# A change to a kernel

A Trainium2 kernel in raw Bass for eight cores. Each change is traced through the code before it is run; then its result is given, and at the end why.

## The inputs

From the reference program:

~~~python
kernel_name = 'mk_prb_d1_jaxref_1024_2ffdf8'
def setup_inputs(seed: int = 0):
    np.random.seed(seed)
    _w = jnp.asarray
    def _L0_attn_setup():
        import jax, jax.numpy as jnp
        import numpy as np
        D_MODEL = 1024
        D_STATE = 128
        D_CONV = 4
        EXPAND = 2
        HEADDIM = 64
        D_INNER = EXPAND * D_MODEL
        NHEADS = D_INNER // HEADDIM
        CONV_DIM = D_INNER + 2 * D_STATE
        D_IN_PROJ = 2 * D_INNER + 2 * D_STATE + NHEADS
        EPS = 1e-05
        B, L = (2, 4096)
        key = jax.random.key(seed)
        ks = jax.random.split(key, 8)
        return {'x': jax.random.normal(ks[0], (B, L, D_MODEL), dtype=jnp.float32), 'in_proj_w': jax.random.normal(ks[1], (D_MODEL, D_IN_PROJ), dtype=jnp.float32) * 0.02, 'conv_w': jax.random.normal(ks[2], (D_CONV, CONV_DIM), dtype=jnp.float32) * 0.2, 'conv_b': jnp.zeros((CONV_DIM,), dtype=jnp.float32), 'norm_w': jnp.ones((D_INNER,), dtype=jnp.float32), 'out_proj_w': jax.random.normal(ks[3], (D_INNER, D_MODEL), dtype=jnp.float32) * 0.02, 'dt_bias': jax.random.normal(ks[4], (NHEADS,), dtype=jnp.float32) * 0.1, 'A_log': jax.random.normal(ks[5], (NHEADS,), dtype=jnp.float32) * 0.1, 'D': jnp.ones((NHEADS,), dtype=jnp.float32)}
    _L0_attn_in = _L0_attn_setup()
    def _L0_ffn_setup():
        import jax, jax.numpy as jnp
        import numpy as np
        NUM_EXPERTS = 8
        TOP_K = 2
        N_EMBD = 1024
        B, T = (4, 2048)
        key = jax.random.key(seed)
        k_x, k_g, k_e = jax.random.split(key, 3)
        x = jax.random.normal(k_x, (B, T, N_EMBD), dtype=jnp.float32)
        scale = 1.0 / np.sqrt(N_EMBD)
        gate_w = jax.random.uniform(k_g, (NUM_EXPERTS, N_EMBD), dtype=jnp.float32, minval=-scale, maxval=scale)
        expert_w = jax.random.uniform(k_e, (NUM_EXPERTS, N_EMBD, N_EMBD), dtype=jnp.float32, minval=-scale, maxval=scale)
        return {'x': x, 'gate_w': gate_w, 'expert_w': expert_w}
    _L0_ffn_in = _L0_ffn_setup()
    _d = {
        "L0_attn_x": _L0_attn_in["x"],
        "L0_attn_in_proj_w": _L0_attn_in["in_proj_w"],
        "L0_attn_conv_w": _L0_attn_in["conv_w"],
        "L0_attn_conv_b": _L0_attn_in["conv_b"],
        "L0_attn_norm_w": _L0_attn_in["norm_w"],
        "L0_attn_out_proj_w": _L0_attn_in["out_proj_w"],
        "L0_attn_dt_bias": _L0_attn_in["dt_bias"],
        "L0_attn_A_log": _L0_attn_in["A_log"],
        "L0_attn_D": _L0_attn_in["D"],
        "L0_ffn_gate_w": _L0_ffn_in["gate_w"],
        "L0_ffn_expert_w": _L0_ffn_in["expert_w"],
    }
    _x0 = _d["L0_attn_x"]
    _d["L0_attn_x"] = jax.random.normal(jax.random.fold_in(jax.random.key(seed), 1), (8, 2048, 1024), dtype=_x0.dtype)
    del _x0
    return _d
~~~

## The kernel

This version passes the check below. Parts that the changes do not touch are left out, as marked.

~~~python
import numpy as np
import ml_dtypes
import concourse.bass as bass
import concourse.mybir as mybir
from concourse.bass_utils import run_bass_kernel_spmd
from contextlib import ExitStack
F32 = mybir.dt.float32
BF16 = mybir.dt.bfloat16
U32 = mybir.dt.uint32
I32 = mybir.dt.int32
BF = ml_dtypes.bfloat16
AF = mybir.ActivationFunctionType
ALU = mybir.AluOpType
AX = mybir.AxisListType
L = 2048
D = 1024
DI = 2048
NH = 32
HP = 64
NCH = 16
NK = 8
NE = 8
NSLOT = 39
# ... lines 24 to 27 left out
XT_AFTER = [25, 27, 29, 31]
NXU = 36
# ... lines 30 to 35 stand in the diff
C_DTB = 106
C_ALOG = 138
# ... lines 38 to 48 left out
C_END = 771
B_ID = 0
B_LTS = 128
B_ONE = 256
# ... lines 53 to 59 left out
class Ring:
# ... lines 61 to 63 left out
    def add(self, key):
        self.of[key] = self.n
        self.n += 1
def transpose_uses():
    r = Ring()
# ... lines 69 to 80 stand in the diff
        if s in G_AFTER:
            r.add(("g", G_AFTER.index(s)))
        if s in BT_AFTER:
            r.add(("bt", BT_AFTER.index(s)))
        if s in XT_AFTER:
            r.add(("xt", XT_AFTER.index(s)))
    return r
def build_nc():
# ... lines 89 to 93 left out
    di("x", [L, D], F32)
    di("wx", [18, 128, NK * 128], F32)
    di("wz", [4, 128, NK * 512], F32)
    di("wdg", [128, NK * 40], F32)
    di("wo", [16, 128, D], F32)
    di("we", [NE, 128, NK * D], F32)
    di("cf", [128, C_END], F32)
    di("cb", [128, B_END], BF16)
    out = nc.dram_tensor("out", [L, D], F32, kind="ExternalOutput").ap()
    xnd = nc.dram_tensor("xnd", [L, D], BF16, kind="Internal").ap()
    ysd = nc.dram_tensor("ysd", [NSLOT * 128, D], BF16, kind="Internal").ap()
    sxd = nc.dram_tensor("sxd", [DI, L], BF16, kind="Internal").ap()
    szd = nc.dram_tensor("szd", [NCH, 128, DI], BF16, kind="Internal").ap()
    tp = transpose_uses()
    with ExitStack() as top:
        E = top.enter_context
        def sem(name):
            return E(nc.semaphore(name))
        cf_ld = sem("cf_ld")
        id_ld = sem("id_ld")
        cb_ld = sem("cb_ld")
# ... lines 115 to 120 stand in the diff
        rstd = sem("rstd")
        nbias = sem("nbias")
# ... lines 123 to 133 left out
        sx_st = [sem("sx_st%d" % i) for i in range(4)]
        bt_tr = sem("bt_tr")
# ... lines 136 to 142 stand in the diff
        dt_sp = sem("dt_sp")
        dt_a = sem("dt_a")
        seg_mm = sem("seg_mm")
# ... lines 146 to 148 left out
        top_dlt = sem("top_dlt")
        top_exp = sem("top_exp")
# ... lines 151 to 165 left out
        e_mm = sem("e_mm")
# ... lines 167 to 169 left out
        wo_cast = sem("wo_cast")
        xf_ld = [sem("xf_ld%d" % i) for i in range(3)]
        x_tr = sem("x_tr")
# ... lines 173 to 196 left out
        def at(name, cols, dt, off):
            return nc.alloc_sbuf_tensor_at(name, [128, cols], dt, offset=off)
        o = base
        CF = at("CF", C_END, F32, o)
        o += C_END * 4 + 56
        o = (o + 63) // 64 * 64
        CB = at("CB", B_END, BF16, o)
# ... lines 204 to 244 left out
        BGO = o
# ... lines 246 to 248 left out
        ZST = [at("ZST%d" % i, 512, BF16, BGO + 6144 + i * 1024)
               for i in range(2)]
        o += L * 4
        XNO = o
        XN = at("XN", NK * L, BF16, XNO)
# ... lines 254 to 280 left out
        ANEG = at("ANEG", NH, F32, r + 1792)
# ... lines 282 to 287 left out
        DLT = at("DLT", NCH, F32, r + 1472)
# ... lines 289 to 304 left out
        HOTP = [at("HOTP%d" % i, D, BF16, room(3, 5 + i)) for i in range(2)]
        HOTV = [at("HOTV%d" % i, 8 * 200, BF16, room(1 + i, 5))
                for i in range(2)]
        p = o
# ... lines 309 to 314 stand in the diff
        p += 16384
        XB = [at("XB%d" % i, 1028, BF16, p + i * 2080) for i in range(2)]
# ... lines 317 to 322 left out
        ZST += [at("ZST%d" % i, 512, BF16, p + (i - 2) * 1024)
# ... lines 324 to 340 left out
        XF = rooms("XF", 3, 2 * DI, BF16, [WZO])
        SX = rooms("SX", 2, DI, BF16, SXO)
        SZ = rooms("SZ", 3, DI, BF16)
        DTX = rooms("DTX", 2, DI, BF16, [DTXO, XSTO])
        XD = rooms("XD", 2, DI, BF16)
        XC = rooms("XC", NXC, D, F32)
        U = rooms("U", NXC, D, BF16)
        S = rooms("S", 2, DI, BF16)
        YB, T1, T2, SQJ = [rooms(n, 1, DI, BF16)[0]
# ... lines 350 to 353 left out
        PA = E(nc.psum_tensor([128, 2048], F32))
        PT = E(nc.psum_tensor([128, 1024], F32))
        PZ = E(nc.psum_tensor([128, 1024], F32))
        PTB = PT[:].bitcast(BF16)
        ident = CB[:, B_ID:B_ID + 128]
        def v3(ap, a):
            return ap.rearrange("p (a b) -> p a b", a=a)
# ... lines 361 to 371 left out
        def read_out(key):
# ... lines 373 to 377 left out
            if kind == "rank":
# ... lines 379 to 394 left out
        def wt_of(ft):
            return ft % NWT, ft // NWT + 1
# ... lines 397 to 407 stand in the diff
                return BFM[:, half * D:(half + 1) * D]
            if ft == 1:
                return CFM[:, half * D:(half + 1) * D]
            return SXF[sx_no[n] % 4][:]
        def prog_sync(e):
# ... lines 413 to 421 left out
                            in_=SXF[m % 4][:]).then_inc(sx_st[m % 4], 16)
            def store_z(u):
# ... lines 424 to 430 stand in the diff
                for u in range(NZU - 4, NZU):
                    z_stored(e, u)
            def store_tokens(c):
                e.wait_ge(xn_act, c + 1)
                e.dma_start(out=xnd[c * 128:(c + 1) * 128, :], in_=XNT[c][:]
                            ).then_inc(xnd_st, 16)
# ... lines 437 to 439 left out
            for c in range(1, NCH):
                tokens(c)
# ... lines 442 to 452 stand in the diff
            for u in range(z_after(NXU - 1), NZU):
                store_z(u)
            def out_weights(kt):
                if kt == 0:
                    e.wait_ge(z_mm, NZU)
                if kt >= 2:
                    e.wait_ge(wo_cast, kt - 1)
                e.dma_start(out=WOS[kt % 2][:], in_=d["wo"][kt]
                            ).then_inc(wo_ld[kt % 2], 16)
            def slot_out(s):
                b = s % 2
# ... lines 464 to 484 stand in the diff
                if c == 0:
                    e.wait_ge(e_mm, NSLOT)
                if c >= 3:
                    e.wait_ge(gate, c - 2)
                e.dma_start(out=SZ[b][:], in_=szd[c]).then_inc(sz_ld[b], 16)
# ... lines 490 to 500 left out
            def last_out():
                c = NCH - 1
                b = c % NXC
                for j in range(2):
                    sl = slice(j * 512, j * 512 + 512)
                    e.wait_ge(fin, NCH + j)
                    e.dma_start(out=out[c * 128:(c + 1) * 128, sl],
                                in_=XC[b][:, sl]).then_inc(out_st[b], 16)
# ... lines 509 to 533 stand in the diff
            for b in range(NXC):
                extra = 1 if b == (NCH - 1) % NXC else 0
                e.wait_ge(out_st[b], 16 * ((NCH - 1 - b) // NXC + 1 + extra))
        def prog_gpsimd(e):
            def proj_weights(ft):
                b, nth = wt_of(ft)
                if ft >= NWT:
                    e.wait_ge(xh_mm, 2 * (ft - NWT) + 2)
                e.dma_start(out=WT[b][:], in_=d["wx"][ft]
                            ).then_inc(wt_ld[b], 16)
# ... lines 544 to 551 stand in the diff
                            ).then_inc(we_ld, 16)
            def expert(i):
                for k in range(NK):
                    expert_row(i, k)
            def rstd_of(c):
                e.wait_ge(ln_st, c + 1)
                e.tensor_scalar(RSTD[:, c:c + 1], MV[:, 2 * c + 1:2 * c + 2],
                                EPS, None, ALU.add).then_inc(rstd, 1)
# ... lines 560 to 580 left out
            e.memset(HALO[:], 0.0).then_inc(zero, 1)
            e.memset(MHALF[:], -0.5).then_inc(mhalf, 1)
# ... lines 583 to 595 stand in the diff
                    proj_weights(0)
                if c == 12:
# ... lines 598 to 609 stand in the diff
                if n % 2 == 0 and NWT <= n // 2 + 3 < 18:
                    proj_weights(n // 2 + 3)
                if n == 3:
# ... lines 613 to 631 stand in the diff
                    slot_in(0)
                    slot_in(1)
            for s in range(2, NSLOT):
# ... lines 635 to 646 left out
            def add_second(c):
                b = c % NXC
                e.wait_ge(y1_ld[b], 16 * (c // NXC + 1))
                e.indirect_dma_start(
# ... lines 651 to 653 left out
                    compute_op=ALU.add).then_inc(y2_add[b], 16)
# ... lines 655 to 657 left out
            for c in range(NCH):
                e.wait_ge(ssq, c + 1)
                e.tensor_scalar(RMS[:, c:c + 1], SS[:, c:c + 1], EPS, None,
                                ALU.add).then_inc(ms_eps, 1)
# ... lines 662 to 668 left out
        def prog_tensor(e):
            def xn_transpose(c):
                e.wait_ge(xn_act, c + 1)
                if c == 0:
                    e.wait_ge(id_ld, 16)
                tp_wait(e, ("xn", c))
                dst = tpb(("xn", c), True)
                for k in range(NK):
                    li = e.transpose(dst[:, k * 128:(k + 1) * 128],
                                     XNT[c][:, k * 128:(k + 1) * 128], ident)
                li.then_inc(xn_tr, 1)
            def dt_gate(c):
                e.wait_ge(xn_ev, c + 1)
                if c == 0:
                    e.wait_ge(wdg_ld, 16)
                o_ = 1024 + c // 8 * 512 + c % 8 * 40
                dst = PA[:, o_:o_ + 40]
                for k in range(NK):
                    li = e.matmul(dst, XN[:, k * L + c * 128:
                                          k * L + (c + 1) * 128],
                                  WDG[:, k * 40:(k + 1) * 40],
                                  start=(k == 0), stop=(k == NK - 1))
                li.then_inc(dl_mm, 1)
            def x_proj(n):
# ... lines 693 to 698 stand in the diff
                    e.wait_ge(acc0, n - 1)
                for k in range(NK):
                    for j in range(2):
                        li = e.matmul(
                            PA[:, (n % 2) * 1024 + j * 512:
                               (n % 2) * 1024 + (j + 1) * 512],
                            WT[b][:, k * 128:(k + 1) * 128],
                            XN[:, k * L + half * D + j * 512:
                               k * L + half * D + (j + 1) * 512],
                            start=(k == 0), stop=(k == NK - 1))
# ... lines 709 to 725 stand in the diff
                e.matmul(tpb(("seg", 0)), CF[:, C_MSEG:C_MSEG + 128], DTA[:],
                         start=True, stop=True).then_inc(seg_mm, 1)
                tp_wait(e, ("seg", 1))
                dst = tpb(("seg", 1))
                e.matmul(dst[:, 0:480], CF[:, C_MAFT:C_MAFT + 128],
                         DTA[:, 0:480], start=True, stop=False)
                e.matmul(dst[:, 0:480], CF[:, C_MMID:C_MMID + 128],
                         DTA[:, 32:512], start=False, stop=True
                         ).then_inc(seg_mm, 1)
            def ranks():
                e.wait_ge(cb_ld, 16)
                e.wait_ge(sel, 1)
                tp_wait(e, ("rank", 0))
                dst = tpb(("rank", 0))
                e.matmul(dst[:, 0:128], CB[:, B_LTS:B_LTS + 128], MSUM[:],
                         start=True, stop=False)
                for c in range(NCH - 1):
                    m = NCH - 1 - c
                    e.matmul(v3(dst[:, (c + 1) * 8:128], m),
                             CB[:, B_ONE:B_ONE + 128],
                             mid(MSUM[:, c * 8:(c + 1) * 8], m, 8),
                             start=False, stop=(c == NCH - 2))
                for c in range(NCH):
                    li = e.matmul(dst[:, 128:136], CB[:, B_ONE:B_ONE + 128],
                                  MSUM[:, c * 8:(c + 1) * 8],
                                  start=(c == 0), stop=(c == NCH - 1))
                li.then_inc(rank_mm, 1)
            def slot_ids(g):
                if g == 0:
                    tp_wait(e, ("ids", 0))
                dst = tpb(("ids", 0))[:, 0:200]
                e.wait_ge(hot, g + 1)
                for i in range(8):
                    li = e.matmul(dst, HOTP[g % 2][:, i * 128:(i + 1) * 128],
                                  HOTV[g % 2][:, i * 200:(i + 1) * 200],
# ... lines 761 to 788 stand in the diff
                for j in range(4):
                    c = 4 * q4 + j
                    li = e.matmul(dst[:, j * 128:(j + 1) * 128],
# ... lines 792 to 794 left out
                li.then_inc(g_mm, 1)
            def b_transpose(i):
                tp_wait(e, ("bt", i))
                dst = tpb(("bt", i), True)
                for j in range(8):
                    c = 8 * i + j
                    li = e.transpose(dst[:, j * 128:(j + 1) * 128],
                                     BFM[:, c * 128:(c + 1) * 128], ident)
# ... lines 803 to 809 stand in the diff
                else:
                    if c == 2:
                        e.wait_ge(st_ev, NSLOT)
# ... lines 813 to 816 left out
                for j in range(8):
                    o_ = (h * 8 + j) * 256 + c % 2 * 128
                    li = e.transpose(dst[:, j * 128:(j + 1) * 128],
                                     XF[b][:, o_:o_ + 128], ident)
                li.then_inc(x_tr, 1)
            def slot_transpose(s):
# ... lines 823 to 825 left out
                for k in range(NK):
                    li = e.transpose(dst[:, k * 128:(k + 1) * 128],
                                     XST[s % 3][:, k * 128:(k + 1) * 128],
                                     ident)
                li.then_inc(st_tr, 1)
            def slot_expert(s):
                if s == 0:
                    e.wait_ge(we_ld, 16 * NK * NE)
# ... lines 834 to 843 left out
                for k in range(NK):
                    for j in range(2):
                        li = e.matmul(
# ... lines 847 to 857 left out
                li.then_inc(e_mm, 1)
# ... lines 859 to 873 left out
            def p_half(c, h):
                e.wait_ge(dtx, c + 1)
                if c == 0 and h == 0:
                    e.wait_ge(e_ev, NSLOT)
# ... lines 878 to 880 left out
                for j in range(2):
                    if c > 0:
                        o_ = h * 1024 + j * 512
# ... lines 884 to 886 left out
                for j in range(2):
                    o_ = h * 1024 + j * 512
                    li = e.matmul(PA[:, j * 512:(j + 1) * 512],
# ... lines 890 to 892 left out
                li.then_inc(p_mm, 1)
            def y_half(c, h):
# ... lines 895 to 897 left out
                if c == 0 and h == 0:
                    e.wait_ge(dtx, 1)
                    e.wait_ge(e_ev, NSLOT - 1)
# ... lines 901 to 903 left out
                for j in range(2):
                    if c > 0:
                        o_ = h * 1024 + j * 512
# ... lines 907 to 910 left out
                for j in range(2):
                    o_ = h * 1024 + j * 512
                    li = e.matmul(PA[:, 1024 + j * 512:1536 + j * 512],
# ... lines 914 to 916 left out
                li.then_inc(y_mm, 1)
            def y_transpose(c):
# ... lines 919 to 922 left out
                for k in range(16):
                    li = e.transpose(PTB[:, k * 128:(k + 1) * 128],
                                     GG[c % 2][:, k * 128:(k + 1) * 128],
                                     ident)
                    if k % 8 == 7:
                        li.then_inc(yt_tr, 1)
            def out_proj(c):
                if c == 0:
                    e.wait_ge(z_ev, NZU)
                    e.wait_ge(wo_cast, 16)
# ... lines 933 to 938 left out
                for k, j in order:
# ... lines 940 to 944 left out
                    li = e.matmul(PZ[:, j * 512:(j + 1) * 512],
# ... lines 946 to 949 left out
                    if c == NCH - 1 and k == 15:
                        li.then_inc(o_mm, 1)
                if c < NCH - 1:
                    li.then_inc(o_mm, 1)
# ... lines 954 to 971 left out
        def prog_scalar(e):
# ... lines 973 to 978 left out
            def x_out(n):
                ft, half = unit(n)
                b = n % 2
                ps = PA[:, b * 1024:(b + 1) * 1024]
# ... lines 983 to 995 left out
                e.activation(ACC[b][:], ps, AF.Identity,
                             scale=CF[:, C_CW + ft * 4:C_CW + ft * 4 + 1],
                             bias=CF[:, C_CB + ft:C_CB + ft + 1]
                             ).then_inc(acc0, 1)
            def x_silu(n):
# ... lines 1001 to 1003 left out
                    e.wait_ge(sx_st[m % 4], 16 * (m // 4))
                e.activation(silu_out(n), ACC[n % 2][:], AF.Silu
# ... lines 1006 to 1016 stand in the diff
                src = v3(PA[:, 1024 + h * 512:1344 + h * 512], 8)
# ... lines 1018 to 1021 left out
            e.wait_ge(zero, 1)
# ... lines 1023 to 1032 stand in the diff
            for n in range(NXU + 1):
                if n < NXU:
# ... lines 1035 to 1056 stand in the diff
                                 ).then_inc(seg_exp, 1)
                    e.wait_ge(seg_mm, 2)
                    e.activation(WST[:, 0:480], tpb(("seg", 1))[:, 0:480],
                                 AF.Exp).then_inc(wst_ev, 1)
            def out_weight(kt):
                e.wait_ge(wo_ld[kt % 2], 16 * (kt // 2 + 1))
                e.activation(WOUT[:, kt * D:(kt + 1) * D], WOS[kt % 2][:],
                             AF.Identity, scale=CF[:, C_NW + kt:C_NW + kt + 1]
                             ).then_inc(wo_cast, 1)
            def slot_t_out(s):
# ... lines 1067 to 1069 left out
                else:
                    e.wait_ge(e_mm, s - 1)
                e.copy(XTT[s % 2][:], tpb(("slot", s), True)
                       ).then_inc(st_ev, 1)
            def sx_out(c, h):
                e.wait_ge(x_tr, 2 * c + h + 1)
# ... lines 1076 to 1084 left out
            for u in range(z_after(NXU - 1), NZU):
                z_out(u)
            for s in range(NSLOT):
                if s + 1 < NSLOT:
                    slot_t_out(s + 1)
                if s + 1 in XT_AFTER:
                    i = XT_AFTER.index(s + 1)
# ... lines 1092 to 1094 left out
            def y_out(c, h):
# ... lines 1096 to 1098 left out
                e.copy(YB[:, h * 1024:(h + 1) * 1024],
                       PA[:, 1024:2048]).then_inc(yb_ev, 1)
# ... lines 1101 to 1125 left out
        def prog_vector(e):
# ... lines 1127 to 1133 left out
            def x_conv(n):
# ... lines 1135 to 1138 left out
                for t in range(1, 4):
                    if t > 1:
                        e.drain()
                    li = e.scalar_tensor_tensor(
                        ACC[b][:], XB[b][:, 4 - t:1028 - t],
                        CF[:, C_CW + ft * 4 + t:C_CW + ft * 4 + t + 1],
                        ACC[b][:], ALU.mult, ALU.add)
                li.then_inc(conv, 1)
            def xn_out(c):
                e.wait_ge(xn_tr, c + 1)
                e.tensor_copy(v3(XN[:], NK)[:, :, c * 128:(c + 1) * 128],
                              v3(tpb(("xn", c), True), NK)
                              ).then_inc(xn_ev, 1)
            def first_of(m, mask):
# ... lines 1153 to 1156 left out
                e.tensor_tensor(v3(PRI[:], NCH), v3(EQ[:], NCH),
                                mid(CF[:, C_IOTR:C_IOTR + 8], NCH, 8),
# ... lines 1159 to 1162 left out
                e.tensor_tensor(v3(mask, NCH), v3(PRI[:], NCH),
                                inner(MXP[:], NCH, 8), ALU.is_equal)
# ... lines 1165 to 1172 stand in the diff
                e.scalar_tensor_tensor(DTE[:], DTR[:], -1.0, DTR[:],
                                       ALU.mult, ALU.max).then_inc(dt_abs, 1)
            def top_two():
# ... lines 1176 to 1179 left out
                e.scalar_tensor_tensor(LG2[:], M1[:], -3e38, LOG[:],
                                       ALU.mult, ALU.add)
# ... lines 1182 to 1185 left out
                e.tensor_tensor(DLT[:], TOP2[:], TOP1[:], ALU.subtract
                                ).then_inc(top_dlt, 1)
                first_of(LG2[:], M2[:])
# ... lines 1189 to 1194 stand in the diff
                e.drain()
                e.tensor_tensor(v3(DTA[:], NCH), v3(DTF[:], NCH),
                                mid(ANEG[:], NCH, NH), ALU.mult
                                ).then_inc(dt_a, 1)
                e.wait_ge(top_exp, 1)
                e.tensor_scalar(TOP1[:], DLT[:], 1.0, None, ALU.add)
# ... lines 1201 to 1203 left out
                e.tensor_tensor(W12[:, 16:32], DLT[:], W12[:, 0:16], ALU.mult)
# ... lines 1205 to 1216 left out
            def positions():
                e.wait_ge(rank_mm, 1)
                ps = tpb(("rank", 0))
                e.tensor_copy(NCNT[:], ps[:, 128:136])
                e.drain()
                e.tensor_tensor(v3(CMP[:, 0:128], 8), inner(NCNT[:], 8, 16),
                                mid(CF[:, C_J128:C_J128 + 16], 8, 16),
                                ALU.is_gt)
                e.drain()
                e.reduce_sum(SLT[:], v3(CMP[:, 0:128], 8), axis=AX.X)
                e.drain()
                e.tensor_tensor(v3(CMP[:, 0:64], 8), mid(SLT[:], 8, 8),
                                v3(CF[:, C_LT8:C_LT8 + 64], 8), ALU.mult)
                e.drain()
                e.reduce_sum(SBAS[:], v3(CMP[:, 0:64], 8), axis=AX.X)
                e.drain()
                e.tensor_tensor(SINC[:], SBAS[:], SLT[:], ALU.add)
                e.tensor_scalar(SBAS[:], SBAS[:], 128.0, None, ALU.mult)
                e.drain()
                e.tensor_tensor(v3(POS[:], NCH), v3(ps[:, 0:128], NCH),
                                mid(SBAS[:], NCH, 8), ALU.add
                                ).then_inc(rank_ev, 1)
                e.drain()
                e.tensor_tensor(M1[:], M1[:], POS[:], ALU.mult)
                e.tensor_tensor(M2[:], M2[:], POS[:], ALU.mult)
                e.drain()
                e.reduce_sum(POSF[:, 0:16], v3(M1[:], NCH), axis=AX.X)
                e.reduce_sum(POSF[:, 16:32], v3(M2[:], NCH), axis=AX.X)
                e.drain()
                e.tensor_copy(PU1[:], POSF[:, 0:16])
                e.tensor_copy(PU2[:], POSF[:, 16:32])
                e.tensor_tensor(v3(CMP[:], 40), mid(SINC[:], 40, 8),
                                inner(CF[:, C_IOTS:C_IOTS + 40], 40, 8),
                                ALU.is_le)
                e.drain()
                e.reduce_sum(ESF[:, 0:40], v3(CMP[:], 40)[:, :, 0:7],
                             axis=AX.X)
                e.drain()
                e.tensor_scalar(ESI[:, 0:40], ESF[:, 0:40], float(D),
                                None, ALU.mult).then_inc(route, 1)
            def one_hot(g):
                i8 = slice(g * 8, (g + 1) * 8)
                e.drain()
                e.tensor_tensor(v3(CMP[:], 8), inner(POSF[:, i8], 8, 40),
                                mid(CF[:, C_J128S:C_J128S + 40], 8, 40),
                                ALU.is_ge)
                e.drain()
                e.reduce_sum(SLOT[:, i8], v3(CMP[:], 8), axis=AX.X)
                e.drain()
                e.scalar_tensor_tensor(OFFS[:, i8], SLOT[:, i8], -128.0,
                                       POSF[:, i8], ALU.mult, ALU.add)
                e.tensor_tensor(v3(HIT[:], 8), inner(SLOT[:, i8], 8, 40),
                                mid(CF[:, C_IOTS:C_IOTS + 40], 8, 40),
                                ALU.is_equal)
                if g >= 2:
                    e.wait_ge(ids_mm, g - 1)
                e.drain()
                e.tensor_tensor(v3(HOTP[g % 2][:], 8),
                                inner(OFFS[:, i8], 8, 128),
                                mid(CB[:, B_IOT:B_IOT + 128], 8, 128),
                                ALU.is_equal)
                hv = v3(HOTV[g % 2][:], 8)
                e.tensor_scalar(hv[:, :, 0:40], v3(HIT[:], 8),
                                CF[:, C_IOTP:C_IOTP + 1], None, ALU.mult)
                c0 = C_CHK + (g % 2) * 8
                e.tensor_tensor(hv[:, :, 40:80], v3(HIT[:], 8),
                                inner(CF[:, c0:c0 + 8], 8, 40), ALU.mult)
                for i, part in enumerate((WHI, WMID, WLO)):
                    li = e.tensor_tensor(
                        hv[:, :, 80 + i * 40:120 + i * 40], v3(HIT[:], 8),
                        inner(part[:, i8], 8, 40), ALU.mult)
                li.then_inc(hot, 1)
            def ids_out():
# ... lines 1290 to 1294 left out
                e.scalar_tensor_tensor(IDF[:], ps[:, 40:80], 128.0, IDF[:],
                                       ALU.mult, ALU.add)
                e.tensor_tensor(WSL[:], WSL[:], ps[:, 120:160], ALU.add)
                e.drain()
                e.tensor_copy(IDX[:], IDF[:]).then_inc(ids_ev, 1)
                e.tensor_tensor(WSL[:], WSL[:], ps[:, 160:200], ALU.add
                                ).then_inc(ids_ev, 1)
# ... lines 1302 to 1328 stand in the diff
                if q4 == 0:
                    for i in range(4):
                        e.wait_ge(sx_st[i], 16 * 8)
                    for u in range(NZU - 4, NZU):
                        z_stored(e, u)
# ... lines 1334 to 1341 left out
            def slot_out(s):
                e.wait_ge(e_mm, s + 1)
                if s >= 2:
                    e.wait_ge(ys_st[s % 2], 16 * (s // 2))
                e.tensor_scalar(YST[s % 2][:],
                                PA[:, (s % 2) * 1024:(s % 2 + 1) * 1024],
                                WSL[:, s:s + 1], None, ALU.mult
                                ).then_inc(e_ev, 1)
            def decay_x(c):
                e.wait_ge(sx_ev, 2 * c + 2)
                if c == 1:
                    e.wait_ge(st_tr, NSLOT)
                if c >= 2:
                    e.wait_ge(y_mm, 2 * (c - 1))
                e.tensor_tensor(v3(DTX[c % 2][:], HP), v3(SX[c % 2][:], HP),
                                mid(DTER[:, c * NH:(c + 1) * NH], HP, NH),
                                ALU.mult).then_inc(dtx, 1)
            def skip_x(c):
                if c == 0:
                    e.wait_ge(e_mm, NSLOT)
                e.tensor_tensor(v3(XD[c % 2][:], HP), v3(SX[c % 2][:], HP),
                                mid(DVB[:], HP, NH), ALU.mult
                                ).then_inc(xd, 1)
            def state_new(c, h):
                e.wait_ge(p_mm, 2 * c + h + 1)
                sl = slice(h * 1024, (h + 1) * 1024)
# ... lines 1368 to 1371 left out
            def decay_y(c, h):
                e.wait_ge(yb_ev, 2 * c + h + 1)
                sl = slice(h * 1024, (h + 1) * 1024)
# ... lines 1375 to 1403 left out
            def last_residual():
# ... lines 1405 to 1408 left out
                for j in range(2):
                    sl = slice(j * 512, j * 512 + 512)
# ... lines 1411 to 1458 left out
def _consts(conv_w, conv_b, norm_w, dt_bias, a_log, dvec):
    pm = _perm()
# ... lines 1461 to 1467 left out
    cf[:, C_ALOG:C_ALOG + NH] = a_log[None]
    cf[:, C_DV:C_DV + NH] = dvec[None]
# ... lines 1470 to 1472 left out
    cf[:, C_LT8:C_LT8 + 64] = (b < a).reshape(-1)
# ... lines 1474 to 1490 left out
def make_inputs(L0_attn_x, L0_attn_in_proj_w, L0_attn_conv_w, L0_attn_conv_b,
# ... lines 1492 to 1496 left out
    pm = _perm()
    wi = f32(L0_attn_in_proj_w)
    def tiles(w, n, f):
        return np.ascontiguousarray(
            w.reshape(NK, 128, n, f).transpose(2, 1, 0, 3)
            .reshape(n, 128, NK * f))
    wxbc = np.concatenate([wi[:, 2 * DI:2 * DI + 256], wi[:, DI:2 * DI][:, pm]],
# ... lines 1504 to 1514 stand in the diff
                                .reshape(16, 128, D)),
        we=np.ascontiguousarray(we.reshape(NE, NK, 128, D).transpose(0, 2, 1, 3)
                                .reshape(NE, 128, NK * D)),
# ... lines 1518 to 1525 left out
~~~

## The check

Each version is built for the chip and then run in the instruction-level simulator with its race detector on. The run must end, and the outputs must be finite and agree with the reference within bounds. A version can fail by a data race, a semaphore race, a deadlock, NaN or inf, wrong values, a read of memory that it has not written, or a refusal by the build. The simulator fills memory that was never written with NaN and refuses most reads of bytes that still belong to an earlier tile.

## Change 1, to the kernel above

~~~diff
--- before.py
+++ after.py
@@ -30,6 +30,10 @@
 NZU = 64
 NZL = 6
 NWT = 4
+N_RANK = 9
+N_SEG = 13
+HOT_AT = [15, 17, 20, 22]
+IDS_AT = [18, 20, 23, 25]
 C_CW = 0
 C_CB = 72
 C_NW = 90
@@ -69,12 +73,12 @@
     for c in range(NCH):
         r.add(("xn", c))
     for n in range(NXU):
-        if n == 11:
+        if n == N_RANK:
+            r.add(("rank", 0))
+        if n == N_SEG:
             r.add(("seg", 0))
             r.add(("seg", 1))
-        if n == 12:
-            r.add(("rank", 0))
-        if n == 15:
+        if n == IDS_AT[0]:
             r.add(("ids", 0))
     for s in range(NSLOT):
         r.add(("slot", s))
@@ -115,6 +119,7 @@
         wdg_ld = sem("wdg_ld")
         wt_ld = [sem("wt_ld%d" % i) for i in range(NWT)]
         wz_ld = [sem("wz_ld%d" % i) for i in range(2)]
+        wq_ld = [sem("wq_ld%d" % i) for i in range(4)]
         we_ld = sem("we_ld")
         x_ld = [sem("x_ld%d" % i) for i in range(NCH)]
         ln_st = sem("ln_st")
@@ -136,7 +141,7 @@
         bt_ev = sem("bt_ev")
         z_mm = sem("z_mm")
         z_ev = sem("z_ev")
-        z0_st = [sem("z0_st%d" % i) for i in range(4)]
+        z0_st = [sem("z0_st%d" % i) for i in range(8)]
         z_st = [sem("z_st%d" % i) for i in range(4)]
         a_neg = sem("a_neg")
         dt_abs = sem("dt_abs")
@@ -309,6 +314,7 @@
         XSTO = p
         XST = [at("XST%d" % i, D, BF16, p + i * 2048) for i in range(3)]
         SXF.append(at("SXF3", D, BF16, p + 4096))
+        ZSTX = [at("ZSTX%d" % i, 512, BF16, p + i * 1024) for i in range(4)]
         p += 3 * 2048
         WZO = p
         WZ = [at("WZ%d" % i, NK * 512, BF16, p + i * 8192) for i in range(2)]
@@ -397,11 +403,19 @@
         def xf_of(p):
             b = 0 if p < 2 else (p - 1) % 3
             return b, (p + 1 if p < 2 else (p - 2) // 3 + (3 if b == 0 else 1))
+        def z_buf(u):
+            if u < NCH:
+                return (ZST + ZSTX)[u % 8]
+            return ZST[u % 4]
         def z_stored(e, u):
             if u < NCH:
-                e.wait_ge(z0_st[u % 4], 16 * (u // 4 + 1))
+                e.wait_ge(z0_st[u % 8], 16 * (u // 8 + 1))
             else:
                 e.wait_ge(z_st[u % 4], 16 * ((u - NCH) // 4 + 1))
+        def z_bank(u):
+            if u == 2 or u == 3:
+                return PA[:, (u - 2) * 512:(u - 1) * 512]
+            return PZ[:, u % 2 * 512:(u % 2 + 1) * 512]
         def silu_out(n):
             ft, half = unit(n)
             if ft == 0:
@@ -424,7 +438,7 @@
                 blk, c = u // 16, u % 16
                 e.wait_ge(z_ev, u + 1)
                 e.dma_start(out=szd[c, :, blk * 512:(blk + 1) * 512],
-                            in_=ZST[u % 4][:]).then_inc(z_st[u % 4], 16)
+                            in_=z_buf(u)[:]).then_inc(z_st[u % 4], 16)
             def all_stored():
                 for i in range(4):
                     e.wait_ge(sx_st[i], 16 * 8)
@@ -442,11 +456,11 @@
             e.dma_start(out=CF[:], in_=d["cf"]).then_inc(cf_ld, 16)
             e.dma_start(out=CB[:, 128:], in_=d["cb"][:, 128:]
                         ).then_inc(cb_ld, 16)
-            for c in range(NCH):
-                store_tokens(c)
             for n in range(NXU + 1):
                 if n >= 1 and n - 1 in sx_no:
                     store_x(n - 1)
+                if n < NCH:
+                    store_tokens(n)
                 if n < NXU:
                     for u in range(z_after(n - 1), z_after(n)):
                         store_z(u)
@@ -464,21 +478,22 @@
                 e.wait_ge(e_ev, s + 1)
                 e.dma_start(out=ysd[s * 128:(s + 1) * 128, :], in_=YST[b][:]
                             ).then_inc(ys_st[b], 16)
-            def pair_x(p):
+            def pair_x(p, j):
                 b, nth = xf_of(p)
-                if p == 0:
-                    all_stored()
-                    e.wait_ge(wo_cast, 16)
-                if p == 2:
-                    e.wait_ge(e_mm, NSLOT)
-                if p == 1:
-                    e.wait_ge(x_tr, 4)
-                if p >= 4:
-                    e.wait_ge(x_tr, 4 * p - 8)
+                if j == 0:
+                    if p == 0:
+                        all_stored()
+                        e.wait_ge(wo_cast, 16)
+                    if p == 2:
+                        e.wait_ge(e_mm, NSLOT)
+                    if p == 1:
+                        e.wait_ge(x_tr, 4)
+                    if p >= 4:
+                        e.wait_ge(x_tr, 4 * p - 8)
                 e.dma_start(
-                    out=v3(XF[b][:], 16),
+                    out=v3(XF[b][:], 16)[:, 4 * j:4 * j + 4, :],
                     in_=sxd.rearrange("(a q) t -> q a t", q=128)[
-                        :, :, p * 256:(p + 1) * 256]
+                        :, 4 * j:4 * j + 4, p * 256:(p + 1) * 256]
                 ).then_inc(xf_ld[b], 16)
             def chunk_z(c):
                 b = c % 3
@@ -509,25 +524,30 @@
             for s in range(NSLOT):
                 if s < 16:
                     out_weights(s)
-                if s == 20:
-                    pair_x(0)
-                if s == 33:
-                    pair_x(1)
+                if 19 <= s < 23:
+                    pair_x(0, s - 19)
+                if 32 <= s < 36:
+                    pair_x(1, s - 32)
                 slot_out(s)
             chunk_z(0)
-            pair_x(2)
+            for j in range(4):
+                pair_x(2, j)
             chunk_z(1)
             chunk_res(0)
             chunk_z(2)
             chunk_res(1)
-            pair_x(3)
+            for j in range(4):
+                pair_x(3, j)
             for c in range(NCH):
                 if c + 3 < NCH:
                     chunk_z(c + 3)
-                if c % 2 == 0 and 4 <= c // 2 + 3 < NCH // 2:
-                    pair_x(c // 2 + 3)
+                j = c % 2 * 2
+                if 4 <= c // 2 + 3 < NCH // 2:
+                    pair_x(c // 2 + 3, j)
                 if c >= 1:
                     chunk_out(c - 1)
+                if 4 <= c // 2 + 3 < NCH // 2:
+                    pair_x(c // 2 + 3, j + 1)
                 if c + 2 < NCH:
                     chunk_res(c + 2)
             last_out()
@@ -544,8 +564,13 @@
             def z_weights(blk):
                 if blk >= 2:
                     e.wait_ge(z_mm, 16 * (blk - 1))
-                e.dma_start(out=WZ[blk % 2][:], in_=d["wz"][blk]
+                e.dma_start(out=WZ[blk % 2][:], in_=d["wz"][blk],
+                            max_dma_last_dim=4096
                             ).then_inc(wz_ld[blk % 2], 16)
+            def z_quarter(q):
+                sl = slice(q * 1024, (q + 1) * 1024)
+                e.dma_start(out=WZ[0][:, sl], in_=d["wz"][0][:, sl]
+                            ).then_inc(wq_ld[q], 16)
             def expert_row(i, k):
                 e.dma_start(out=WE[k][:, i * D:(i + 1) * D],
                             in_=d["we"][i][:, k * D:(k + 1) * D]
@@ -583,13 +608,14 @@
             e.wait_ge(mhalf, 1)
             def store_z(u):
                 e.wait_ge(z_ev, u + 1)
-                e.dma_start(out=szd[u, :, 0:512], in_=ZST[u % 4][:]
-                            ).then_inc(z0_st[u % 4], 16)
+                e.dma_start(out=szd[u, :, 0:512], in_=z_buf(u)[:]
+                            ).then_inc(z0_st[u % 8], 16)
             e.dma_start(out=WDG[:], in_=d["wdg"]).then_inc(wdg_ld, 16)
-            z_weights(0)
+            for q in range(4):
+                z_quarter(q)
             for c in range(NCH):
-                if c >= 5:
-                    store_z(c - 5)
+                if c >= 7:
+                    store_z(c - 7)
                 rstd_of(c)
                 shift_of(c)
                 if c == 8:
@@ -598,12 +624,18 @@
                     z_weights(1)
                 if c == 14:
                     proj_weights(1)
-            for u in range(NCH - 5, NCH):
-                if u == NCH - 3:
+            for u in range(NCH - 7, NCH):
+                if u == NCH - 5:
                     proj_weights(2)
                     proj_weights(3)
                 store_z(u)
             e.wait_ge(xn_act, NCH)
+            EARLY = ([(i, k) for i in range(4) for k in range(NK)]
+                     + [(7, k) for k in range(NK)]
+                     + [(4, k) for k in range(NWT, NK)]
+                     + [(6, k) for k in (0, 4, 5, 6)])
+            LATE = ([(6, k) for k in (1, 2, 3, 7)]
+                    + [(5, k) for k in range(NK)])
             for n in range(NXU + 1):
                 if n >= 1:
                     e.wait_ge(xh_mm, n)
@@ -613,19 +645,21 @@
                     z_weights(2)
                 if n == 15:
                     z_weights(3)
-                if n == 16:
+                if n == 17:
                     e.wait_ge(xn_tr, NCH)
                     e.wait_ge(xnd_st, 16 * NCH)
-                if n == 22:
+                if n == 27:
                     e.wait_ge(dec, 1)
                     e.wait_ge(ids_ev, 2)
-                if n < 28:
-                    i = (0, 1, 2, 3, 7, 6, 5)[n // 4]
-                    expert_row(i, n % 4 * 2)
-                    expert_row(i, n % 4 * 2 + 1)
-                if n == 28 or n == 29:
-                    expert_row(4, 2 * n - 52)
-                    expert_row(4, 2 * n - 51)
+                if n < 25 and n != 16:
+                    m = n - (n > 16)
+                    rows = EARLY[2 * m:2 * m + 2]
+                elif 27 <= n < 33:
+                    rows = LATE[2 * (n - 27):2 * (n - 27) + 2]
+                else:
+                    rows = []
+                for i, k in rows:
+                    expert_row(i, k)
                 if n >= 30 and n % 2 == 0:
                     expert_row(4, (n // 2 - 1) % NWT)
                 if n == 33:
@@ -693,6 +727,8 @@
                 ft, half = unit(n)
                 b, nth = wt_of(ft)
                 e.wait_ge(wt_ld[b], 16 * nth)
+                if n == 0:
+                    e.wait_ge(z_ev, 4)
                 if n == 1:
                     e.wait_ge(dl_ev, 2)
                 if n >= 2:
@@ -709,17 +745,34 @@
                 li.then_inc(xh_mm, 1)
             def z_proj(u):
                 blk, c = u // 16, u % 16
-                e.wait_ge(wz_ld[blk % 2], 16 * (blk // 2 + 1))
-                if u >= 2:
+                if blk >= 1:
+                    e.wait_ge(wz_ld[blk % 2], 16 * ((blk + 1) // 2))
+                if u >= 6:
                     e.wait_ge(z_ev, u - 1)
-                b = u % 2
+                elif u >= 4:
+                    e.wait_ge(z_ev, u - 3)
                 for k in range(NK):
+                    if blk == 0:
+                        rhs = WZ[0][:].rearrange("p (q k f) -> p k q f",
+                                                 q=4, k=NK)[:, k]
+                    else:
+                        rhs = WZ[blk % 2][:, k * 512:(k + 1) * 512]
                     li = e.matmul(
-                        PZ[:, b * 512:(b + 1) * 512],
+                        z_bank(u),
                         XN[:, k * L + c * 128:k * L + (c + 1) * 128],
-                        WZ[blk % 2][:, k * 512:(k + 1) * 512],
+                        rhs, start=(k == 0), stop=(k == NK - 1))
+                li.then_inc(z_mm, 1)
+            def z_part(c, q):
+                e.wait_ge(wq_ld[q], 16)
+                for k in range(NK):
+                    o_ = q * 1024 + k * 128
+                    li = e.matmul(
+                        z_bank(c)[:, q * 128:(q + 1) * 128],
+                        XN[:, k * L + c * 128:k * L + (c + 1) * 128],
+                        WZ[0][:, o_:o_ + 128],
                         start=(k == 0), stop=(k == NK - 1))
-                li.then_inc(z_mm, 1)
+                if q == 3:
+                    li.then_inc(z_mm, 1)
             def segments():
                 e.wait_ge(dt_a, 1)
                 tp_wait(e, ("seg", 0))
@@ -761,28 +814,45 @@
                                   start=(g == 0 and i == 0),
                                   stop=(g == 3 and i == 7))
                 li.then_inc(ids_mm, 1)
-            for c in range(4):
-                xn_transpose(c)
-                if c >= 1:
-                    dt_gate(c - 1)
-            for c in range(NCH):
-                if c >= 3:
-                    dt_gate(c)
+            xn_transpose(0)
+            xn_transpose(1)
+            dt_gate(0)
+            z_part(0, 0)
+            z_part(0, 1)
+            xn_transpose(2)
+            dt_gate(1)
+            z_part(1, 0)
+            z_part(1, 1)
+            z_part(0, 2)
+            xn_transpose(3)
+            dt_gate(2)
+            z_part(2, 0)
+            z_part(2, 1)
+            z_part(1, 2)
+            z_part(2, 2)
+            z_part(0, 3)
+            z_part(1, 3)
+            xn_transpose(4)
+            dt_gate(3)
+            z_part(2, 3)
+            for q in range(4):
+                z_part(3, q)
+            xn_transpose(5)
+            for c in range(4, NCH):
+                dt_gate(c)
                 z_proj(c)
-                if c == 2:
-                    xn_transpose(4)
-                if 3 <= c < NCH - 2:
+                if c < NCH - 2:
                     xn_transpose(c + 2)
             for n in range(NXU):
                 x_proj(n)
                 for u in range(z_after(n - 1), z_after(n)):
                     z_proj(u)
-                if n == 11:
+                if n == N_RANK:
+                    ranks()
+                if n == N_SEG:
                     segments()
-                if n == 12:
-                    ranks()
-                if 15 <= n < 19:
-                    slot_ids(n - 15)
+                if n in IDS_AT:
+                    slot_ids(IDS_AT.index(n))
             def products(q4):
                 tp_wait(e, ("g", q4))
                 dst = tpb(("g", q4))
@@ -803,7 +873,7 @@
                 li.then_inc(bt_tr, 1)
             def x_transpose(c, h):
                 b, nth = xf_of(c // 2)
-                e.wait_ge(xf_ld[b], 16 * nth)
+                e.wait_ge(xf_ld[b], 64 * nth)
                 if c < 2:
                     tp_wait(e, ("xt", 2 * c + h))
                     dst = tpb(("xt", 2 * c + h), True)
@@ -1006,11 +1076,13 @@
                              ).then_inc(silu, 1)
             def z_out(u):
                 e.wait_ge(z_mm, u + 1)
-                if u >= 4:
+                if 16 <= u < 20:
+                    z_stored(e, u - 8)
+                elif u >= 20:
                     z_stored(e, u - 4)
-                e.activation(ZST[u % 4][:],
-                             PZ[:, u % 2 * 512:(u % 2 + 1) * 512],
-                             AF.Silu
+                elif u >= 8:
+                    z_stored(e, u - 8)
+                e.activation(z_buf(u)[:], z_bank(u), AF.Silu
                              ).then_inc(z_ev, 1)
             def dt_out(h):
                 e.wait_ge(dl_mm, 8 * (h + 1))
@@ -1023,10 +1095,10 @@
             e.activation(WST[:, 0:1], HALO[:, 0:1], AF.Identity)
             for c in range(NCH):
                 normalise(c)
-                if c >= 3:
-                    z_out(c - 3)
+                if c >= 4:
+                    z_out(c - 4)
             dt_out(0)
-            for u in range(NCH - 3, NCH):
+            for u in range(NCH - 4, NCH):
                 z_out(u)
             dt_out(1)
             e.wait_ge(cf_ld, 16)
@@ -1035,22 +1107,21 @@
                     x_out(n)
                 if n >= 1:
                     x_silu(n - 1)
-                if n == 7:
-                    e.activation(ANEG[:], CF[:, C_ALOG:C_ALOG + NH], AF.Exp
-                                 ).then_inc(a_neg, 1)
                 if n < NXU:
                     for u in range(z_after(n - 1), z_after(n)):
                         z_out(u)
                 if n == 8:
+                    e.activation(ANEG[:], CF[:, C_ALOG:C_ALOG + NH], AF.Exp
+                                 ).then_inc(a_neg, 1)
                     e.wait_ge(dt_abs, 1)
                     e.activation(DTE[:], DTE[:], AF.Exp, scale=-1.0
                                  ).then_inc(dt_sp, 1)
+                    e.wait_ge(top_dlt, 1)
+                    e.activation(DLT[:], DLT[:], AF.Exp).then_inc(top_exp, 1)
                     e.wait_ge(dt_sp, 1)
                     e.activation(DTE[:], DTE[:], AF.Ln, bias=1.0
                                  ).then_inc(dt_sp, 1)
-                    e.wait_ge(top_dlt, 1)
-                    e.activation(DLT[:], DLT[:], AF.Exp).then_inc(top_exp, 1)
-                if n == 11:
+                if n == N_SEG:
                     e.wait_ge(seg_mm, 1)
                     e.activation(EC[:], tpb(("seg", 0)), AF.Exp)
                     e.activation(E2[:], tpb(("seg", 0)), AF.Exp, scale=-1.0
@@ -1165,8 +1236,6 @@
                 e.drain()
             def dt_first():
                 e.wait_ge(dl_ev, 2)
-                e.wait_ge(a_neg, 1)
-                e.tensor_scalar_mul(ANEG[:], ANEG[:], -1.0)
                 e.tensor_tensor(v3(DTR[:], NCH), v3(DTR[:], NCH),
                                 mid(CF[:, C_DTB:C_DTB + NH], NCH, NH), ALU.add)
                 e.drain()
@@ -1189,6 +1258,8 @@
                 e.tensor_tensor(MSUM[:], M1[:], M2[:], ALU.add
                                 ).then_inc(sel, 1)
             def dt_second():
+                e.wait_ge(a_neg, 1)
+                e.tensor_scalar_mul(ANEG[:], ANEG[:], -1.0)
                 e.wait_ge(dt_sp, 2)
                 e.scalar_tensor_tensor(DTF[:], DTR[:], 0.0, DTE[:],
                                        ALU.max, ALU.add)
@@ -1302,27 +1373,31 @@
             for c in range(NCH + 2):
                 if c < NCH:
                     stats(c)
-                if c >= 2:
+                if c == 1:
+                    xn_out(0)
+                if c >= 3:
                     xn_out(c - 2)
             e.wait_ge(cf_ld, 16)
             e.tensor_copy(DVB[:], CF[:, C_DV:C_DV + NH])
             for n in range(NXU):
                 x_conv(n)
-                if n == 7:
+                if n == 4:
                     dt_first()
+                if n == 6:
                     top_two()
-                if n == 8:
+                if n == 9:
                     dt_second()
                 if n == 11:
+                    positions()
+                if n == N_SEG + 1:
                     dt_third()
-                if n == 12:
-                    positions()
-                if n == 13:
                     e.wait_ge(cb_ld, 16)
+                    e.wait_ge(seg_mm, 2)
+                if n == HOT_AT[0]:
                     e.wait_ge(xnd_st, 16 * NCH)
-                if 13 <= n < 17:
-                    one_hot(n - 13)
-                if n == 18:
+                if n in HOT_AT:
+                    one_hot(HOT_AT.index(n))
+                if n == IDS_AT[3] + 1:
                     ids_out()
             def products_out(q4):
                 e.wait_ge(g_mm, q4 + 1)
@@ -1504,11 +1579,14 @@
                           axis=1)
     wdg = np.concatenate([wi[:, 2 * DI + 256:], f32(L0_ffn_gate_w).T], axis=1)
     we = f32(L0_ffn_expert_w).transpose(0, 2, 1)
+    wz = tiles(wi[:, :DI][:, pm], 4, 512)
+    wz[0] = (wz[0].reshape(128, NK, 4, 128).transpose(0, 2, 1, 3)
+             .reshape(128, NK * 512))
     cf, cb = _consts(f32(L0_attn_conv_w), f32(L0_attn_conv_b),
                      f32(L0_attn_norm_w), f32(L0_attn_dt_bias),
                      f32(L0_attn_A_log), f32(L0_attn_D))
     shared = dict(
-        wx=tiles(wxbc, 18, 128), wz=tiles(wi[:, :DI][:, pm], 4, 512),
+        wx=tiles(wxbc, 18, 128), wz=wz,
         wdg=np.ascontiguousarray(wdg.reshape(NK, 128, 40).transpose(1, 0, 2)
                                  .reshape(128, NK * 40)),
         wo=np.ascontiguousarray(f32(L0_attn_out_proj_w)[pm]
~~~

### Trace

1. The diff, in order.
 - New constants move ranks, segments, one-hot and ids. The PT ring order becomes rank, seg0, seg1, ids.
 - `wq_ld[4]` is added, and `z0_st` grows from 4 to 8.
 - `ZSTX` is four 1024-byte tiles at `p`, over `XST`.
 - `z_buf`, `z_stored` and `z_bank` choose the staging tile, semaphore and PSUM bank. Units 2 and 3 use PA.
 - Sync interleaves `store_tokens` and splits `pair_x` in four.
 - GpSimd gets quarter loads of WZ[0], `store_z` at lag 7, and reordered expert rows.
 - Tensor gets `z_part`, a block-0 view, new waits and `xf_ld` at 64.
 - Scalar gets `z_out` waits, lag 4 and an Exp reorder.
 - Vector gets a new `xn_out` order and moved routing steps.
 - The host permutes `wz[0]`.

2. PT ring. xn takes 0 to 15, rank 16, seg0 17, seg1 18, ids 19, slots from 20. seg1 shares a half with rank, whose last reader raises `rank_ev` on Vector at n=11, while segments run on Tensor at n=13. `ranks` at n=9 waits for `sel`, raised at Vector n=6. ids follows seg0, read at Scalar n=13. No cycle appears.

3. Does `z_part` break accumulation? Each 128-column group runs k=0..7 to its end before another group opens in its bank. The PSUM page of the Trainium skill says that the first matmul clears bits over the bank, not data. Finished columns 0:128 keep their sums while 128:256 start, and no group is open across another in one bank.

4. Banks. Units 0 and 1 use PZ, 2 and 3 use PA[:, 0:1024]. u=4 waits `z_ev` 1, u=5 waits 2, u=6 waits 5, so each PZ bank has been read. `x_proj(0)` waits `z_ev` 4 before writing PA[:, 0:1024]. `dt_gate` stays at PA 1024 and above. These reuses are ordered.

5. Do the weights match? Host order is q, k, f: quarter q holds columns q*1024 + k*128. `z_part` reads exactly that. The view `(q k f) -> p k q f` at `[:, k]` gives 4 by 128 elements, with q matching output columns q*128. The two-dimensional output against a three-dimensional moving operand holds 512 elements on both sides. Block 1 waits `wz_ld[1]` 16, block 2 `wz_ld[0]` 16, block 3 `wz_ld[1]` 32, which are the increments issued.

6. Front loop for deadlock. Vector evacuates xn0 at c=1, xn1 at c=3, xn15 at c=17: all sixteen. `z_out(0)` follows `normalise(4)`. The PE needs `xn_act` 4 for `z_mm` 1. GpSimd at c=7 waits `z_ev` 1, available after `normalise(4)`; at c=15 it waits `z_ev` 9, after `normalise(12)`. `z_out(8)` needs the store of unit 0, issued at c=7. It moves on.

7. Tokens. `store_tokens(15)` comes at Sync n=15, after `store_x(14)`, which needs `x_silu(14)`. Vector waits `xnd_st` 256 only after `x_conv(15)`, so conv 15 exists. GpSimd waits for it at n=17. No cycle.

8. `pair_x`. Four transfers give 64 per use, and `x_transpose` waits `64 * nth`. Pairs 4 to 7 come at c=2..9 with j=0,1 on even c and 2,3 on odd c, the reuse wait sitting at j=0. Closed.

9. Expert rows. EARLY has 32+8+4+4 = 48 rows, sent by 24 trips (n=0..15, 17..24). LATE has 12 rows over n=27..32. With four WT rows from n=30 on, the total is 64. HOTP at rooms (3,5),(3,6) and HOTV at (1,5),(2,5) fall to LATE, after `dec` and `ids_ev`. The tenants of (6,4..6) stand in lines left out.

10. Softplus. `a_neg` is raised at Scalar n=8, consumed at Vector n=9. `top_dlt` comes from Vector n=6. ANEG is negated in `dt_second` ahead of the drain and the DTA product. Ordered.

11. Staging tiles. Units 0..15 use `(ZST + ZSTX)[u % 8]`, so units 4..7 and 12..15 live in ZSTX at p..p+4096. `XST[0]` is p..p+2048 and `XST[1]` p+2048..p+4096: ZSTX0 and 1 lie in XST[0], ZSTX2 and 3 in XST[1]. SXF3 begins at p+4096, clear of them.

12. Which waits cover their stores? `z_out(8..15)` waits units 0..7. `z_out(16..19)` waits u-8, units 8..11, at `z0_st[0..3]` 32. `z_out(20)` onward waits u-4, unit 16 and up, on `z_st`. Who then waits `z0_st[4..7]` at 32, the stores of units 12..15? Before the change, `z_out(16..19)` called `z_stored(e, u - 4)` and covered exactly those.

13. Other waiters. `all_stored` waits `sx_st` and `z_stored` for units 60..63, which are `z_st`. The wait at `products_out(0)` is the same. `store_z` on GpSimd waits only `z_ev`. The printed n=33 branch calls `slot_in(0)` and `slot_in(1)` with no store wait beside it. `slot_in`'s body is left out, but the diff leaves it unchanged, from a version where XST had no z tenant.

14. What follows? `slot_in(0)` gathers into XST[0] while nothing waits for the transfers reading units 12 and 13 from it. Units 14 and 15 stand likewise against XST[1]. Also `chunk_z(12..15)` loads `szd[c]` on Sync, whose first 512 columns were written by those stores. Its `e_mm` wait passes through compute and later loads, not through `z0_st[4..7]`. The DMA page of the Trainium skill says that DMAs through one engine are not ordered as to writing and that the completion semaphore is the ordering available. Large distance in time makes correct values likely, but supplies no wait.

15. Weighing. PSUM reuse, layout, counts and queues close. The remaining fault is that the final increments of `z0_st[4..7]` have no printed waiter, while their source bytes are overwritten and their DRAM bytes read. This holds on every schedule as a missing order. The earliest pair met would be the gather into XST against the ZSTX store, then the szd read. A data race is forecast. Doubt remains over left-out lines and over whether later waited transfers of the same software queue count as ordering.

Verdict before the run: it fails with a data race (chance of passing: 27 in 100).

### Result

The version passed the check. It also gave the right result on a Trainium2 chip.

## Why change 1 passed

A near version failed with a data race:

~~~text
RaceCondition: Single-core race (core 0)
WRITE(HOTV0_154) without proper synchronization with prior op WRITE(WE1_75) that updates we_ld to 672, but this WRITE only waited on we_ld >= 448. The prior op is SDMA packets on SWDGE queue 0 (qPoolDynamic) engines 0,1,2,3,4,5,6,7,8,9,10,11,12,13,14,15 (#79 on engine 0).
Prior Instruction I-8550 :  PL DMACopy out=[dt.bfloat16@WE1_75_set+6144:[[8192, 128], [1, 1024]]] in=[dt.float32@we_set+6292480:[[8192, 128], [1, 1024]]] queue=qPoolDynamic mode=Copy oob_is_err=True cce_op=AluOpType.bypass single_packet=False ant_dge_precooked=False  update:S[we_ld]+=16
[cut]
~~~

From that version to this one:

~~~diff
--- before.py
+++ after.py
@@ -631,4 +631,10 @@
                 store_z(u)
             e.wait_ge(xn_act, NCH)
+            EARLY = ([(i, k) for i in range(4) for k in range(NK)]
+                     + [(7, k) for k in range(NK)]
+                     + [(4, k) for k in range(NWT, NK)]
+                     + [(6, k) for k in (0, 4, 5, 6)])
+            LATE = ([(6, k) for k in (1, 2, 3, 7)]
+                    + [(5, k) for k in range(NK)])
             for n in range(NXU + 1):
                 if n >= 1:
@@ -648,13 +654,11 @@
                 if n < 25 and n != 16:
                     m = n - (n > 16)
-                    i = (0, 1, 2, 3, 7, 6)[m // 4]
-                    expert_row(i, m % 4 * 2)
-                    expert_row(i, m % 4 * 2 + 1)
-                if 27 <= n < 31:
-                    expert_row(5, 2 * n - 54)
-                    expert_row(5, 2 * n - 53)
-                if n == 31 or n == 33:
-                    expert_row(4, n - 27)
-                    expert_row(4, n - 26)
+                    rows = EARLY[2 * m:2 * m + 2]
+                elif 27 <= n < 33:
+                    rows = LATE[2 * (n - 27):2 * (n - 27) + 2]
+                else:
+                    rows = []
+                for i, k in rows:
+                    expert_row(i, k)
                 if n >= 30 and n % 2 == 0:
                     expert_row(4, (n // 2 - 1) % NWT)
@@ -1390,5 +1394,5 @@
                     e.wait_ge(cb_ld, 16)
                     e.wait_ge(seg_mm, 2)
-                if n == HOT_AT[1]:
+                if n == HOT_AT[0]:
                     e.wait_ge(xnd_st, 16 * NCH)
                 if n in HOT_AT:
~~~

The closest risk is the reordered expert rows over the routing scratch. `HOTV` tiles hold `8 * 200` BF16 values, 3200 bytes from `room(1 + i, 5)`. A row of `D` values is 2048 bytes, so each tile covers expert columns 5 and 6 of `WE[1]` or `WE[2]`. `HOTP` takes (3,5) and (3,6). `one_hot` writes them at trips 15, 17, 20 and 22, and `slot_ids` reads them up to `IDS_AT[3]`, 25.

As (expert, k) rows, `LATE` holds (6,1), (6,2), (6,3), (6,7) and all of expert 5. They are issued from n=27, behind `e.wait_ge(ids_ev, 2)`.

The near version sent expert 6 in plain order. At n=21, m=20, it issued (6,0) and (6,1), rows 41 and 42; 42*16 is the message's 672. The output offset 6144 is 6*1024, and input 6292480 is 6*1048576 + 1024, so the row is i=6, k=1. Nothing ordered it with the `HOTV0` write of `one_hot` at g=2, made at Vector n=20; the tile of g=0 is read by `slot_ids(0)` before `x_proj(20)`, whose increment the Pool has waited for at n=21.

The deciding rule comes from the code: between a DMA and a compute engine, a room's later tenant must be issued behind a wait, or on the same engine an explicit drain, that covers its earlier tenant's accesses. The message names no pair for the moved `xnd_st` wait; what its old place would do alone is not run.

The trace in hindsight. The forecast was wrong. Steps 12 and 13 rightly found no direct waiter for `z0_st[4..7]` at 32, but steps 14 and 15 took that as a missing order. The stores of units 12 to 15 go out on the Pool queue, before `proj_weights(4)` at n=2. `x_proj(8)` waits `e.wait_ge(wt_ld[b], 16 * nth)` for that load, and the Pool waits `xh_mm` up to 33 before `slot_in(0)`.

The Trainium skill's page on DMA says that on SWDGE all 16 engines post the increment, each landing after every earlier write from that engine. So the stores have landed before the gather. `chunk_z` is covered as well, through `e_mm` and `e.wait_ge(we_ld, 16 * NK * NE)`. Step 14 cited only the half of the page about unawaited DMAs; step 15 named the right doubt and left it untested. The passing version does not have that fault.

Step 9 placed `HOTV` in (1,5) and (2,5) only. Its 3200 bytes also reach (1,6) and (2,6), and (1,6) is the room of the row that the message names in the near version.

To carry over. When loads are reordered over scratch, size each tile in bytes and list every room it spans. Before calling an unwaited DMA a race, check whether a later, awaited DMA on the same software queue already covers it through its 16 strongly ordered increments.
